# A change to a kernel

A Trainium2 kernel in Tile. Each change is traced through the code before it is run; then its result is given, and at the end why.

## The inputs

From the reference program:

~~~python
kernel_name = 'mk_conv_seq_d2_conv_nchw256_6d8f5b'
~~~

The reference program's inputs, by name, type and shape:

~~~text
x: float32 [4, 256, 64, 64]
L0_conv_wq: float32 [32, 256]
L0_conv_bq: float32 [32]
L0_conv_wk: float32 [32, 256]
L0_conv_bk: float32 [32]
L0_conv_wv: float32 [256, 256]
L0_conv_bv: float32 [256]
L0_conv_gamma: float32 [1]
L1_conv_gn1_w: float32 [256]
L1_conv_gn1_b: float32 [256]
L1_conv_f_w: float32 [96, 256]
L1_conv_f_b: float32 [96]
L1_conv_v_w: float32 [96, 256]
L1_conv_v_b: float32 [96]
L1_conv_proj_w: float32 [256, 96]
L1_conv_proj_b: float32 [256]
L1_conv_sim_alpha: float32 []
L1_conv_sim_beta: float32 []
L1_conv_ls1: float32 [256]
L1_conv_gn2_w: float32 [256]
L1_conv_gn2_b: float32 [256]
L1_conv_mlp_w1: float32 [1024, 256]
L1_conv_mlp_b1: float32 [1024]
L1_conv_mlp_w2: float32 [256, 1024]
L1_conv_mlp_b2: float32 [256]
L1_conv_ls2: float32 [256]
L1_conv_dw_w: float32 [256]
L1_conv_dw_g: float32 [256]
L1_conv_dw_b: float32 [256]
L1_conv_dw_m: float32 [256]
L1_conv_dw_v: float32 [256]
L1_conv_pw_w: float32 [256, 256]
L1_conv_pw_g: float32 [256]
L1_conv_pw_b: float32 [256]
L1_conv_pw_m: float32 [256]
L1_conv_pw_v: float32 [256]
~~~

## The kernel

This version passes the check below. Parts that the changes do not touch are left out, as marked.

~~~python
from contextlib import ExitStack
import concourse.bass as bass
import concourse.tile as tile
from concourse import mybir
from concourse.masks import make_identity
from concourse._compat import with_exitstack
F32 = mybir.dt.float32
AF = mybir.ActivationFunctionType
ALU = mybir.AluOpType
AX = mybir.AxisListType
P = 128
B, C, H, W = 4, 256, 64, 64
N = H * W
KC = C // P
NB = 512
NBLK = N // NB
XT = 1024
D = 32
HEADS, HD = 4, 24
ED = HEADS * HD
HID = 4 * C
GN_EPS = 1e-5
BN_EPS = 1e-3
L2_EPS = 1e-12
RG, GRP = 4, N // NB
LEAD, SLOTS = 9, 10
PC = [
# ... lines 28 to 30 left out
PV = {"b1": 0, "f_b": 8, "bq": 9, "bk": 10, "alpha": 11, "beta": 12, "gamma": 13}
NPV = 14
K_H4, K_H64, K_BD, K_POOL = 0, 4, 68, 164
NK = 676
# ... lines 35 to 52 left out
):
    nc = tc.nc
    PSUM = bass.MemoryType.PSUM
    const = ctx.enter_context(tc.tile_pool(name="const", bufs=1))
    big = ctx.enter_context(tc.tile_pool(name="big", bufs=1))
    spool = ctx.enter_context(tc.tile_pool(name="spool", bufs=N // XT + SLOTS))
    work = ctx.enter_context(tc.tile_pool(name="work", bufs=2))
    small = ctx.enter_context(tc.tile_pool(name="small", bufs=2))
    ps_s = ctx.enter_context(tc.tile_pool(name="ps_s", bufs=2, space=PSUM))
    ps_a = ctx.enter_context(tc.tile_pool(name="ps_a", bufs=1, space=PSUM))
    ps_m = ctx.enter_context(tc.tile_pool(name="ps_m", bufs=2, space=PSUM))
    def load_x(b, t):
        xb = x[b].rearrange("(k p) h w -> p k (h w)", p=P)
        xt = spool.tile([P, KC, XT], F32, tag="s", name=f"x_{b}_{t}")
        for k in range(KC):
            nc.sync.dma_start(out=xt[:, k, :], in_=xb[:, k, t * XT : (t + 1) * XT])
        return xt
    def loaded(name, ap, shape):
        t = const.tile(shape, F32, name=name)
        nc.sync.dma_start(out=t, in_=ap)
        return t
    wqk_s = const.tile([P, KC, 2, D], F32, name="wqk_s")
# ... lines 75 to 77 left out
    bqk_s = const.tile([P, 2], F32, name="bqk_s")
# ... lines 79 to 84 left out
    gbv = const.tile([P, KC], F32, name="gbv")
# ... lines 86 to 89 left out
    pool_w = const.tile([P, 8, 32], F32, name="pool_w")
# ... lines 91 to 94 left out
    wfv_l = spool.tile([P, KC, 2 * ED], F32, tag="s", name="wfv_l")
    nc.sync.dma_start(out=wfv_l, in_=wfv.rearrange("(k p) m -> p k m", p=P))
    mix = const.tile([P, KC, 2, 2 * ED + 32], F32, name="mix")
    for f in range(2):
        nc.gpsimd.tensor_copy(mix[:, :, f, 16 : 16 + 2 * ED], wfv_l)
    fvb = const.tile([P, 2 * ED], F32, name="fvb")
    nc.sync.dma_start(out=fvb[:, ED:], in_=v_b.partition_broadcast(P))
    wproj_s = const.tile([ED + 1, C], F32, name="wproj_s")
# ... lines 103 to 105 left out
    w1_s = loaded("w1_s", w1.rearrange("(k p) m -> p k m", p=P), [P, KC, HID])
    w2_s = loaded("w2_s", w2.rearrange("(k p) m -> p k m", p=P), [P, HID // P, C])
    wpw_s = loaded("wpw_s", wpw.rearrange("(k p) m -> p k m", p=P), [P, KC, C])
    ident = const.tile([P, P], F32, name="ident")
    make_identity(nc, ident)
    ones = const.tile([P, P], F32, name="ones")
    nc.gpsimd.memset(ones, 1.0)
    avg = const.tile([P, P], F32, name="avg")
    nc.gpsimd.memset(avg, 1.0 / P)
    left = const.tile([P, P], F32, name="left")
    nc.vector.tensor_tensor(left, ident, avg, ALU.subtract)
    rank = const.tile([P, 4], F32, name="rank")
    for m in range(4):
        nc.gpsimd.memset(rank[:, m : m + 1], 4.0 - m)
    def par(name, k=None):
        i = PC.index(name)
        return pc_s[:, :, i] if k is None else pc_s[:, k, i : i + 1]
    def pvc(name, p=P, off=0):
        i = PV[name] + off
        return pv_s[:p, i : i + 1]
    def rsqrt(dst, src, eps, meanwhile=lambda: None):
        nc.vector.tensor_scalar(dst, src, eps, None, ALU.add)
        nc.scalar.activation(dst, dst, AF.Sqrt)
        meanwhile()
        nc.vector.reciprocal(dst, dst)
    dw_d = const.tile([P, KC], F32, name="dw_d")
    dw_e = const.tile([P, KC], F32, name="dw_e")
    pw_s = const.tile([P, KC], F32, name="pw_s")
    pw_e = const.tile([P, KC], F32, name="pw_e")
    lsb1 = const.tile([P, KC], F32, name="lsb1")
    ab = const.tile([P, 2], F32, name="ab")
    fb_w = const.tile([ED, P], F32, name="fb_w")
    wf_t = const.tile([ED, C], F32, name="wf_t")
    W_A, W_CD = w1_s[:, 0, : HID // 2], w1_s[:, 0, HID // 2 :]
    W_B, W_D = w1_s[:, 1, : HID // 2], w1_s[:, 1, HID // 2 :]
    def derived():
        for s, e, g, v, m, b_ in (
            (dw_d, dw_e, "dw_g", "dw_v", "dw_m", "dw_b"),
            (pw_s, pw_e, "pw_g", "pw_v", "pw_m", "pw_b"),
        ):
            rsqrt(s, par(v), BN_EPS)
            nc.vector.tensor_tensor(s, s, par(g), ALU.mult)
            nc.vector.tensor_tensor(e, s, par(m), ALU.mult)
            nc.vector.tensor_tensor(e, par(b_), e, ALU.subtract)
        nc.vector.tensor_tensor(dw_d, dw_d, par("dw_w"), ALU.mult)
        nc.vector.tensor_tensor(lsb1, par("ls2"), par("mlp_b2"), ALU.mult)
        nc.vector.tensor_tensor(lsb1, lsb1, dw_d, ALU.mult)
        nc.vector.tensor_tensor(dw_e, dw_e, lsb1, ALU.add)
        nc.gpsimd.tensor_tensor(W_CD, W_CD, W_D, ALU.add)
        nc.gpsimd.tensor_scalar(W_D, W_D, -1.0, None, ALU.mult)
        nc.vector.tensor_scalar(gbv, gbv, pvc("gamma"), None, ALU.mult)
        nc.vector.tensor_scalar(ab, pv_s[:, PV["alpha"] : PV["alpha"] + 2], 0.5, None, ALU.mult)
        tps = ps_m.tile([P, NB], F32, tag="m", name="wf_p")
        for k in range(KC):
            nc.tensor.transpose(
                tps[:ED, k * P : (k + 1) * P], mix[:, k, 0, 16 : 16 + ED], ident
            )
        nc.tensor.matmul(tps[:, C : C + ED], fb_w, ident[:ED, :ED], start=True, stop=True)
        nc.vector.tensor_copy(wf_t, tps[:ED, :C])
        nc.vector.tensor_copy(fvb[:, :ED], tps[:, C : C + ED])
    probe = const.tile([P, 1], F32, name="probe")
    nc.gpsimd.memset(probe, 1.0)
    def table(f):
        nc.scalar.activation(probe, probe, f)
    def group_norm(b, which, stats, fill, meanwhile=lambda: None):
        nm = f"{which}_{b}"
        mv = small.tile([P, 2], F32, tag="mv", name=f"mv_{nm}")
        nc.vector.bn_aggr(mv, stats.rearrange("p i s -> p (i s)"))
        ps1 = ps_a.tile([P, NB], F32, tag="a0", name=f"gnm_{nm}")
        nc.tensor.matmul(ps1[:, 0:1], left, mv[:, 0:1], start=True, stop=True)
        nc.tensor.matmul(ps1[:, 1:2], avg, mv[:, 0:1], start=True, stop=True)
        fill(1)
        dv = small.tile([P, 2], F32, tag="dv", name=f"dv_{nm}")
        nc.vector.tensor_copy(dv, ps1[:, 0:2])
        nc.vector.scalar_tensor_tensor(
            mv[:, 1:2], dv[:, 0:1], dv[:, 0:1], mv[:, 1:2], ALU.mult, ALU.add
        )
        nc.vector.tensor_scalar(dv[:, 1:2], dv[:, 1:2], -1.0, None, ALU.mult)
        ps2 = ps_a.tile([P, NB], F32, tag="a1", name=f"gnv_{nm}")
        nc.tensor.matmul(ps2[:, 0:1], avg, mv[:, 1:2], start=True, stop=True)
        rstd = small.tile([P, 1], F32, tag="rstd", name=f"rstd_{nm}")
        rsqrt(rstd, ps2[:, 0:1], GN_EPS, meanwhile)
        fill(3 if which == "gn1" else 1)
        if which == "gn2":
            table(AF.Gelu_apprx_tanh)
        ga = small.tile([P, KC], F32, tag="ga", name=f"ga_{nm}")
        gb = small.tile([P, KC], F32, tag="gb", name=f"gb_{nm}")
        nc.vector.tensor_scalar(ga, par(f"{which}_w"), rstd, None, ALU.mult)
        nc.vector.scalar_tensor_tensor(gb, ga, dv[:, 1:2], par(f"{which}_b"), ALU.mult, ALU.add)
        return ga, gb
    def block(tiles, k, nb):
        o = (nb % 2) * NB
        return tiles[nb // 2][:, k, o : o + NB]
    class Parts:
        pass
    def attention(b, xs):
        own = {}
        stats = small.tile([P, 2 * NBLK, 6], F32, tag="stats", name=f"st1_{b}")
        cells = small.tile([P, KC, NBLK, 4], F32, tag="cells", name=f"cells_{b}")
        qs, slots, mxs, accs, tops, rdens, ts = {}, {}, {}, {}, {}, {}, {}
        def k_half(i):
            if i == 0:
                own["k"] = big.tile([P, GRP, P], F32, tag="k", name=f"k_{b}")
            ps = ps_m.tile([P, 2, 2, P], F32, tag="m", name=f"kp_{b}_{i}")
            for t in range(2):
                for k in range(KC):
                    for r in range(RG):
                        nc.tensor.matmul(
                            ps[r * D : (r + 1) * D, t],
                            wqk_s[:, k, 1],
                            xs[2 * i + t][:, k].rearrange("p (g r n) -> p r g n", g=2, r=RG)[:, r],
                            start=(k == 0),
                            stop=(k == KC - 1),
                        )
            nc.scalar.activation(
                own["k"][:, 4 * i : 4 * i + 4, :].rearrange("p (t g) n -> p t g n", t=2),
                ps,
                AF.Identity,
                bias=bqk_s[:, 1:2],
            )
        vps = {}
        def v_half(i):
            if i == 0:
                own["v"] = big.tile([P, N // P, C], F32, tag="v", name=f"v_{b}")
            if i % 2 == 0:
                vps[0] = ps_m.tile([P, 2, C], F32, tag="m", name=f"vp_{b}_{i // 2}")
# ... lines 232 to 242 left out
        def v_pair(i):
            v_half(2 * i)
            v_half(2 * i + 1)
        def q_four(i):
            ps = ps_m.tile([P, NB], F32, tag="m", name=f"qp_{b}_{i}")
            for k in range(KC):
                for r in range(RG):
                    nc.tensor.matmul(
                        ps[r * D : (r + 1) * D],
                        wqk_s[:, k, 0],
                        block(xs, k, 4 * i + r),
                        start=(k == 0),
                        stop=(k == KC - 1),
                    )
            own["q"] = work.tile([P, NB], F32, tag="q4", bufs=1, name=f"q4_{b}_{i}")
            nc.scalar.activation(own["q"], ps, AF.Identity, bias=bqk_s[:, 0:1])
        def q_block(nb, dma=nc.scalar):
            qs[nb] = work.tile([P, NB], F32, tag="q", name=f"q_{b}_{nb}")
            r = nb % 4
            for g in range(RG):
                dma.dma_start(
                    out=qs[nb][g * D : (g + 1) * D], in_=own["q"][r * D : (r + 1) * D]
                )
        def score(u, hooks=None, later=None):
            nb, g = divmod(u, GRP)
            q_s, k_s = qs[nb], own["k"]
            s = slots[u] = spool.tile([P, RG, NB], F32, tag="s", name=f"s_{b}_{u}")
            halves = [
                ps_s.tile([P, 2, NB], F32, tag="s", name=f"sc_{b}_{u}_{h}") for h in range(2)
            ]
            for r in range(RG):
                rows = slice(r * D, (r + 1) * D)
                nc.tensor.matmul(
                    halves[r // 2][:, r % 2, :], k_s[rows, g, :], q_s[rows, :], start=True, stop=True
                )
            if g == 0:
                tops[nb] = work.tile([P, 2, NB], F32, tag="top", bufs=1, name=f"top_{b}_{nb}")
            top = tops[nb]
            if hooks is not None:
                nc.scalar.copy(s[:, 0:2, :], halves[0])
                hooks.append(lambda: nc.scalar.copy(s[:, 2:4, :], halves[1]))
                for h in range(1 if g == 0 else 0, 2):
                    for i in range(2):
                        later.append(
                            lambda h=h, i=i: nc.vector.tensor_tensor(
                                top[:, i], s[:, i] if g == 0 else top[:, i], s[:, 2 * h + i], ALU.max
                            )
                        )
                return
            nc.scalar.copy(s[:, 0:2, :], halves[0])
            if g == 0:
                nc.vector.tensor_tensor(top, halves[1], s[:, 0:2, :], ALU.max)
            else:
                nc.vector.tensor_tensor(top, halves[1], top, ALU.max)
            nc.scalar.copy(s[:, 2:4, :], halves[1])
            if g:
                nc.vector.tensor_tensor(top, halves[0], top, ALU.max)
        def fold(nb):
            top = tops[nb]
            nc.vector.tensor_tensor(top[:, 0], top[:, 0], top[:, 1], ALU.max)
        def across(nb, tag="w", bufs=3):
            top = tops.pop(nb)
            tp = ps_m.tile([P, 4, P], F32, tag="m", name=f"tt_{b}_{nb}")
            for j in range(4):
                nc.tensor.transpose(tp[:, j, :], top[:, 0, j * P : (j + 1) * P], ident)
            mx = small.tile([P, 4], F32, tag="mx", name=f"mx_{b}_{nb}")
            nc.vector.tensor_reduce(mx, tp, AX.X, ALU.max)
            dg = work.tile([P, 4, P], F32, tag=tag, bufs=bufs, name=f"dg_{b}_{nb}")
            nc.vector.tensor_tensor(
                dg,
                ident.unsqueeze(1).to_broadcast([P, 4, P]),
                mx.unsqueeze(2).to_broadcast([P, 4, P]),
                ALU.mult,
            )
            return dg
        def spread(nb, dg):
            mxs[nb] = ps_m.tile([P, NB], F32, tag="m", name=f"mb_{b}_{nb}")
            nc.tensor.matmul(
                mxs[nb], ones, dg.rearrange("p j n -> p (j n)"), start=True, stop=True
            )
        def exps(u):
            nb, g = divmod(u, GRP)
            s = slots[u]
            if g == 0:
                accs[nb] = work.tile([P, 2, NB], F32, tag="acc", bufs=1, name=f"acc_{b}_{nb}")
            acc = accs[nb]
            for h in range(2):
                sh = s[:, 2 * h : 2 * h + 2, :]
                nc.vector.tensor_tensor(
                    sh, sh, mxs[nb].unsqueeze(1).to_broadcast([P, 2, NB]), ALU.subtract
                )
                nc.scalar.activation(sh, sh, AF.Exp)
            if g == 0:
                nc.gpsimd.tensor_tensor(acc, s[:, 0:2], s[:, 2:4], ALU.add)
            else:
                for h in range(2):
                    nc.gpsimd.tensor_tensor(acc, acc, s[:, 2 * h : 2 * h + 2], ALU.add)
        def weigh(u, av, quarter):
            g = u % GRP
            for c in range(KC):
                nc.tensor.matmul(
                    av[c],
                    own["v"][:, RG * g + quarter, c * P : (c + 1) * P],
                    slots[u][:, quarter, :],
                    start=(g == 0 and quarter == 0),
                    stop=(g == GRP - 1 and quarter == RG - 1),
                )
        def gather(nb):
            acc = accs.pop(nb)
            rdens[nb] = work.tile([P, NB], F32, tag="rden", bufs=1, name=f"rden_{b}_{nb}")
            nc.gpsimd.tensor_tensor(rdens[nb], acc[:, 0], acc[:, 1], ALU.add)
        def clear(nb, av):
            ts[nb] = work.tile([P, KC, NB], F32, tag="t", bufs=1, name=f"t_{b}_{nb}")
            nc.scalar.activation(ts[nb][:, 0], av[0], AF.Identity, scale=pvc("gamma"))
            nc.vector.tensor_scalar(ts[nb][:, 1], av[1], pvc("gamma"), None, ALU.mult)
        def total(nb):
            den = ps_m.tile([P, NB], F32, tag="m", name=f"den_{b}_{nb}")
            nc.tensor.matmul(den, ones, rdens[nb], start=True, stop=True)
            nc.scalar.copy(rdens[nb], den)
        def inverse(nb, pieces):
            for i in pieces:
                r = rdens[nb][:, i * P : (i + 1) * P]
                nc.vector.reciprocal(r, r)
        def add(nb):
            t_s, rden = ts.pop(nb), rdens.pop(nb)
            nc.gpsimd.tensor_tensor(
                t_s, t_s, rden.unsqueeze(1).to_broadcast([P, KC, NB]), ALU.mult
            )
            o = (nb % 2) * NB
            yb = xs[nb // 2][:, :, o : o + NB]
            nc.gpsimd.tensor_tensor(yb, yb, t_s, ALU.add)
        def seen(nb):
            for c in range(KC):
                nc.vector.bn_stats(stats[:, 2 * nb + c, :], block(xs, c, nb))
        def pooled(nb):
            o = (nb % 2) * NB
            nc.vector.tensor_reduce(
                cells[:, :, nb, :],
                xs[nb // 2][:, :, o : o + NB].rearrange("p k (h a w) -> p k a h w", h=8, a=4),
                AX.XY,
                ALU.add,
            )
        units = NBLK * GRP
        half = {}
        def alone():
            nc.vector.tensor_scalar(fb_w, ones[:ED], pvc("f_b", ED), None, ALU.mult)
            k_half(0)
            q_four(0)
            q_block(0, nc.gpsimd)
            q_block(1, nc.gpsimd)
            for i in range(4):
                v_pair(i)
            for u in range(GRP):
                if u == RG - 1:
                    k_half(1)
                hooks, maxima = [], []
                score(u, hooks, maxima)
                for f in hooks + maxima:
                    f()
                v_pair(u + 4)
            fold(0)
            for i in range(GRP + 4, GRP + 6):
                v_pair(i)
            half["dg"] = across(0)
            v_pair(GRP + 6)
            spread(0, half["dg"])
            v_pair(GRP + 7)
            exps(0)
            score(GRP)
        def maximum():
            half["dg"] = across(0, "rden", 1)
        def first():
            spread(0, half["dg"])
        at = {(u, 0): u + LEAD for u in range(units - LEAD)}
        if b:
            for i in range(6):
                del at[i, 0]
            at.update({divmod(3 * i + 2, RG): GRP + i for i in range(7)})
        def due(u, quarter):
            p = at.get((u, quarter))
            if p is not None:
                score(p)
                if p % GRP == GRP - 1:
                    fold(p // GRP)
        def weighting(ahead, fill, early):
            dg, av = None, None
            biased = {u: (i // KC, i % KC) for i, u in enumerate((3, 4, 5, 6, 20, 28, 36, 44))}
            for u in range(units):
                nb, g = divmod(u, GRP)
                more = nb + 1 < NBLK
                if g == 0:
                    av = [
                        ps_a.tile([P, NB], F32, tag=f"a{c}", name=f"av{c}_{b}_{nb}")
# ... lines 436 to 487 left out
            den = ps_m.tile([P, NB], F32, tag="m", name=f"den_{b}_{nb}")
# ... lines 489 to 497 left out
            t_s = work.tile([P, KC, NB], F32, tag="t", bufs=1, name=f"t_{b}_{nb}")
            rec = t_s[:, 1, :P]
            nc.vector.reciprocal(rec, den[:, :P])
            inv = ps_m.tile([P, NB], F32, tag="m", name=f"inv_{b}_{nb}")
            for j in range(4):
# ... lines 503 to 508 left out
                )
            rden = rdens[nb]
            nc.scalar.copy(rden, inv)
            fill(6)
            for c in range(KC):
                yb = block(xs, c, nb)
                nc.vector.tensor_tensor(t_s[:, c], av[c], rden, ALU.mult)
                nc.vector.scalar_tensor_tensor(
                    yb, t_s[:, c], pvc("gamma"), yb, ALU.mult, ALU.add
                )
            seen(nb)
            return stats, cells, lambda: pooled(nb)
        parts = Parts()
        parts.xs, parts.alone, parts.weighting = xs, alone, weighting
        parts.score, parts.fold, parts.q_block = score, fold, q_block
        parts.maximum, parts.first, parts.exps = maximum, first, exps
        parts.projections = [lambda i=i: v_half(i) for i in range(N // P)]
        parts.projections[26:26] = [lambda: k_half(0), lambda: q_four(0), lambda: k_half(1)]
        return parts
    h64_q = h64[:ED].rearrange("p (q h m) -> p q h m", q=4, h=HEADS)
    def cluster(b, ys, stats, cells, rest, fill):
        pool = small.tile([P, KC, 4, 4], F32, tag="pool", bufs=1, name=f"pool_{b}")
        def pooling():
            rest()
            rows = cells.rearrange("p k (r two) a -> p k r two a", two=2)
            nc.vector.tensor_tensor(pool, rows[:, :, :, 0], rows[:, :, :, 1], ALU.add)
            nc.vector.tensor_scalar(pool, pool, 1.0 / 256, None, ALU.mult)
        ga, gb = group_norm(b, "gn1", stats, fill, pooling)
        xns = {}
        def norm(nb):
            xns[nb] = xn = work.tile(
                [P, KC, NB], F32, tag=("t", "acc")[nb % 2], bufs=1, name=f"xn1_{b}_{nb}"
            )
            for k in range(KC):
                dst = xn[:, k, :].rearrange("p (f h w) -> p f h w", f=2, h=8)
                src = block(ys, k, nb).rearrange("p (h f w) -> p f h w", h=8, f=2)
                a, s = ga[:, k : k + 1], gb[:, k : k + 1]
                if nb < 2 and k == 0:
                    nc.vector.tensor_scalar(dst, src, a, s, ALU.mult, ALU.add)
                else:
                    nc.scalar.activation(dst, src, AF.Identity, scale=a, bias=s)
        for k in range(KC):
            nc.vector.tensor_scalar(
                pool[:, k], pool[:, k], ga[:, k : k + 1], gb[:, k : k + 1], ALU.mult, ALU.add
            )
        pcen = ps_a.tile([P, NB], F32, tag="a0", name=f"pcen_{b}")
# ... lines 555 to 562 left out
        cen = small.tile([P, 2, 2, 2, 2], F32, tag="cen", bufs=1, name=f"cen_{b}")
# ... lines 564 to 572 left out
        scr = work.tile([P, 2 * NB], F32, tag="top", bufs=1, name=f"scr_{b}")
# ... lines 574 to 588 left out
        wc = ps_a.tile([P, 4, 64], F32, tag="a1", name=f"wc_{b}")
        lens = ps_a.tile([P, NB], F32, tag="a0", name=f"len_{b}")
        nc.tensor.matmul(lens[:, :64], ones[:ED], cbd[:ED, 1], start=True, stop=True)
        for k in range(KC):
            nc.tensor.matmul(
                wc[:, k, :], wf_t[:, k * P : (k + 1) * P], cbd[:ED, 0], start=True, stop=True
            )
        nc.tensor.matmul(wc[:, 2, :], fb_w, cbd[:ED, 0], start=True, stop=True)
        rsqrt(crn, lens[:, :64], L2_EPS)
        crn_f = crn.rearrange("p (a f s) -> p f a s", a=2, f=2)
        for f, o in enumerate((0, 16 + 2 * ED)):
            nc.vector.tensor_tensor(
                mix[:, :, :, o : o + 16],
# ... lines 602 to 605 left out
        dot_b = small.tile([P, 64], F32, tag="dotb", bufs=1, name=f"dotb_{b}")
        nc.vector.tensor_tensor(dot_b, wc[:, 2], crn, ALU.mult)
        norm(1)
        fill(1)
        vf = [
            spool.tile([P, 2, 4, 2 * ED], F32, tag="s", name=f"vf_{b}_{i}") for i in range(4)
        ]
        prns = [small.tile([P, 64], F32, tag="prn", name=f"prn_{b}_{f}") for f in range(2)]
        sgs = [work.tile([P, NB // 2], F32, tag="w", bufs=3, name=f"sg_{b}_{f}") for f in range(2)]
        sim = spool.tile([P, 8, 4, 32], F32, tag="s", name=f"sim_{b}")
        nc.gpsimd.memset(sim[:, :, :, 16:], 0.0)
        nc.gpsimd.memset(sim[:, :, :, 16:17], 1.0)
        def folded(t):
            return t.rearrange("p (q j s) -> p q j s", q=2, j=8)
        def quad(t):
            return t.rearrange("p (c m) -> p c m", m=4)
        def over_m(t):
            return t.unsqueeze(2).to_broadcast([P, 64, 4])
        def similar(f, meanwhile=lambda: None):
            sg = sgs[f]
            rsqrt(prns[f], prns[f], L2_EPS, meanwhile)
            nc.vector.tensor_tensor(quad(sg), quad(sg), over_m(prns[f]), ALU.mult)
            nc.scalar.activation(sg, sg, AF.Tanh, scale=ab[:, 0:1], bias=ab[:, 1:2])
            if f == 0:
                table(AF.Sqrt)
        def largest(f):
            sg, o, best = sgs[f], oh[:, f * 256 : (f + 1) * 256], bests[f]
            nc.vector.tensor_scalar(sg, sg, 0.5, 0.5, ALU.mult, ALU.add)
            nc.vector.tensor_reduce(best, quad(sg), AX.X, ALU.max)
            nc.vector.tensor_tensor(quad(o), quad(sg), over_m(best), ALU.is_equal)
            nc.vector.tensor_tensor(
                quad(o), quad(o), rank.unsqueeze(1).to_broadcast([P, 64, 4]), ALU.mult
            )
        def weights(f):
            sg, o, best = sgs[f], oh[:, f * 256 : (f + 1) * 256], bests[f]
            nc.vector.tensor_reduce(best, quad(o), AX.X, ALU.max)
            nc.vector.tensor_tensor(quad(o), quad(o), over_m(best), ALU.is_equal)
            own = slice(2 * f, 2 * f + 2)
            s = sim[:, :, own, :16].rearrange("p j q s -> p q j s")
            nc.vector.tensor_tensor(s, folded(sg), folded(o), ALU.mult)
        later = {6: lambda: similar(0), 7: lambda: (largest(0), weights(0))}
        def heads(nb):
            fh, o = nb // 4, nb % 4
            f = vf[nb // 2][:, nb % 2, :, :ED]
            (nc.gpsimd if nb < NBLK - 1 else nc.vector).tensor_tensor(f, f, f, ALU.mult)
            nc.vector.tensor_reduce(
                prns[fh].rearrange("p (q j h) -> p q j h", q=2, j=8)[:, :, 2 * o : 2 * o + 2],
                f.rearrange("p (g j) (h e) -> p g j h e", g=2, h=HEADS),
                AX.X,
                ALU.add,
            )
        for nb in range(NBLK):
# ... lines 658 to 663 left out
            ps = ps_s.tile([P, 2, 2, C], F32, tag="s", name=f"fv_{b}_{nb}")
# ... lines 665 to 674 left out
            for g in range(2):
# ... lines 676 to 683 left out
                nc.vector.tensor_tensor(
                    folded(sgs[fh])[:, g, 2 * o : 2 * o + 2],
                    ps[:, g, :, d0 : d0 + 16],
                    dot_b[:, q * 16 : (q + 1) * 16].unsqueeze(1).to_broadcast([P, 2, 16]),
                    ALU.add,
                )
            if nb:
                heads(nb - 1)
        agg_p = ps_a.tile([P, NB], F32, tag="a0", name=f"agg_{b}")
        def summed(w, first):
            for j in range(8):
                for q in range(4):
                    nc.tensor.matmul(
                        agg_p[q * 32 : (q + 1) * 32, :ED],
                        w(j, q),
                        vf[2 * (q // 2) + j // 4][:, (j // 2) % 2, 2 * (q % 2) + j % 2, ED:],
                        start=(first and j == 0),
                        stop=(not first and j == 7),
                    )
        fill(2)
        summed(lambda j, q: pool_w[:, j], True)
        heads(NBLK - 1)
        similar(1, lambda: fill(2))
        fill(3)
        table(AF.Sqrt)
        largest(1)
        weights(1)
        cnt_p = ps_a.tile([P, NB], F32, tag="a1", name=f"cnt_{b}")
        ohs = oh.rearrange("p (q j s) -> p q j s", q=4, j=8)
        for j in range(8):
            nc.tensor.matmul(
                cnt_p[:ED, :64].rearrange("p (q s) -> p q s", q=4),
                ones[:, :ED],
# ... lines 717 to 719 left out
            )
        summed(lambda j, q: sim[:, j, q, :], False)
        nc.scalar.copy(sums, agg_p[:, :ED])
        nc.vector.tensor_scalar(rc[:ED], cnt_p[:ED, :64], 1.0, None, ALU.add)
        nc.vector.reciprocal(rc[:ED], rc[:ED])
        nc.vector.tensor_tensor(rc[:ED], rc[:ED], h64[:ED], ALU.mult)
        sim_t = work.tile([P, 2, NB], F32, tag="t", bufs=1, name=f"simt_{b}")
        def turned(hb):
            tp = ps_s.tile([P, 2, NB], F32, tag="s", name=f"tp_{b}_{hb}")[:, 0, :]
            for j in range(4):
                nc.tensor.transpose(
                    tp[:, j * P : (j + 1) * P],
                    sim[:, 4 * hb + j].rearrange("p q s -> p (q s)"),
                    ident,
                )
            nc.scalar.copy(sim_t[:, hb], tp)
        turned(0)
        aggt = ps_a.tile([P, NB], F32, tag="a1", name=f"aggt_{b}")
# ... lines 738 to 747 left out
        gp = ps_a.tile([P, NB], F32, tag="a0", name=f"gp_{b}")
# ... lines 749 to 755 left out
        g_s = work.tile([P, C], F32, tag="acc", bufs=1, name=f"g_{b}")
        nc.scalar.copy(g_s, gp[:, :C])
        fill(1)
        stats2 = small.tile([P, 2 * NBLK, 6], F32, tag="stats", name=f"st2_{b}")
        pieces = {}
        def seen(hb, c):
            for q in range(4):
                nc.vector.bn_stats(stats2[:, 4 * q + 2 * hb + c, :], pieces[hb, c, q])
        def products(hb, c, qs):
            if c == 0:
                two = [
                    ps_s.tile([P, 2, NB], F32, tag="s", name=f"op_{b}_{hb}_{c}_{f}")
# ... lines 768 to 770 left out
            else:
                ops = {
                    q: ps_a.tile([P, NB], F32, tag=f"a{q % 2}", name=f"op_{b}_{hb}_{c}_{q}")
                    for q in qs
                }
            for q in qs:
                rows = slice(q * 32, (q + 1) * 32)
                nc.tensor.matmul(
                    ops[q],
                    g_s[rows, c * P : (c + 1) * P],
                    sim_t[rows, hb, :],
                    start=True,
                    stop=True,
                )
            for q in qs:
                y = pieces[hb, c, q] = ys[2 * (q // 2) + hb][:, c, :].rearrange(
                    "p (h f w) -> p f h w", h=16, f=2
                )[:, q % 2]
                if c == 0:
                    nc.vector.scalar_tensor_tensor(
                        y,
                        ops[q].rearrange("p (h w) -> p h w", h=16),
                        par("ls1", c),
                        y,
                        ALU.mult,
                        ALU.add,
                    )
                else:
                    add = work.tile([P, NB], F32, tag="w", bufs=3, name=f"cl_{b}_{hb}_{q}")
                    nc.scalar.activation(add, ops[q], AF.Identity, scale=par("ls1", c))
                    nc.gpsimd.tensor_tensor(
                        y, add.rearrange("p (h w) -> p h w", h=16), y, ALU.add
                    )
        products(0, 0, range(4))
        products(0, 1, (0, 1))
        seen(0, 0)
        fill(2)
        products(0, 1, (2, 3))
        fill(2)
        products(1, 0, range(4))
        products(1, 1, (0, 1))
        fill(2)
        products(1, 1, (2, 3))
        seen(0, 1)
        seen(1, 0)
        seen(1, 1)
        fill(5)
        return stats2
    def mlp(b, ys, stats2, fill, nxt):
        w_bcd, w_bac, w_abcd = (
            work.tile([P, HID // 2], F32, tag="w", bufs=3, name=f"{n}_{b}")
            for n in ("w_bcd", "w_bac", "w_abcd")
        )
        nc.gpsimd.tensor_tensor(w_abcd, W_CD, W_A, ALU.subtract)
        nc.gpsimd.tensor_tensor(w_bac, w_abcd, W_D, ALU.add)
        nc.gpsimd.tensor_tensor(w_bcd, W_B, w_abcd, ALU.subtract)
        ga, gb = group_norm(b, "gn2", stats2, fill)
        fill(N)
        ob = out[b].rearrange("(k p) h w -> p k (h w)", p=P)
        pairs = {}
        HB = NB // 2
        def norm(nb, eng):
            pairs[nb] = pr = spool.tile([P, 2, KC, NB], F32, tag="s", name=f"xn2_{b}_{nb}")
            def scaled(k):
                nc.vector.tensor_scalar(
                    pr[:, 0, k, :],
                    block(ys, k, nb),
                    ga[:, k : k + 1],
                    gb[:, k : k + 1],
                    ALU.mult,
                    ALU.add,
                )
            e, f, g, h = quarters(pr[:, 0])
            t2, t4, t3, _ = quarters(pr[:, 1])
            scaled(0)
            eng.tensor_tensor(f, f, e, ALU.subtract)
            scaled(1)
            eng.tensor_tensor(t2, h, f, ALU.subtract)
            eng.tensor_tensor(t3, e, t2, ALU.subtract)
            eng.tensor_tensor(t4, t2, g, ALU.subtract)
        def quarters(t):
            return t[:, 0, :HB], t[:, 0, HB:], t[:, 1, :HB], t[:, 1, HB:]
        def last(nb):
            zs = pairs.pop(nb)
            ps = ps_s.tile([P, 2, NB], F32, tag="s", name=f"pw_{b}_{nb}")
            for c in range(KC):
                for k in range(KC):
                    nc.tensor.matmul(
                        ps[:, c, :],
                        wpw_s[:, k, c * P : (c + 1) * P],
                        zs[:, 1, k, :],
                        start=(k == 0),
                        stop=(k == KC - 1),
                    )
            def out_c(c):
                o_s = zs[:, 0, c, :]
                nc.scalar.activation(
                    o_s, ps[:, c, :], AF.Relu, scale=pw_s[:, c : c + 1], bias=pw_e[:, c : c + 1]
                )
                nc.sync.dma_start(out=ob[:, c, nb * NB : (nb + 1) * NB], in_=o_s)
            for c in range(KC):
                hooks.append(lambda c=c: out_c(c))
# ... lines 873 to 876 left out
        def product(out, w, j, x):
            nc.tensor.matmul(out, w[:, j * P : (j + 1) * P], x, start=True, stop=True)
        def second(nb, acc, hs, j):
            for i in range(2):
                jj = j + HID // P // 2 * i
                for c in range(KC):
                    yield nc.tensor.matmul(
                        acc[c],
                        w2_s[:, jj, c * P : (c + 1) * P],
                        hs[:, i],
                        start=(j == 0 and i == 0),
                        stop=(j == HID // P // 2 - 1 and i == 1),
                    )
        def first(nb, j, todo):
            e, f, g, h = quarters(pairs[nb][:, 0])
            t2, t4, t3, _ = quarters(pairs[nb][:, 1])
            hs = work.tile([P, 2, NB], F32, tag=("t", "acc")[j % 2], bufs=1, name=f"hs_{b}_{nb}_{j}")
            h1, h2, h3, h4 = quarters(hs)
            u = ps_m.tile([P, NB], F32, tag="m", name=f"hu_{b}_{nb}_{j}")[:, :HB]
            p = ps_m.tile([P, NB], F32, tag="m", name=f"hp_{b}_{nb}_{j}")[:, :HB]
            q = ps_s.tile([P, 2, NB], F32, tag="s", name=f"hq_{b}_{nb}_{j}")[:, 0, :HB]
            act = AF.Gelu_apprx_tanh
            lo, hi = pvc("b1", P, j), pvc("b1", P, j + 4)
            def gelu(dst, src, bias):
                nc.scalar.activation(dst, src, act, bias=bias)
            def mo(n):
                for _ in range(n):
                    next(todo, None)
            def plus(dst, ps, term):
                nc.vector.tensor_tensor(dst, ps, term, ALU.add)
            product(p, W_A, j, e)
            nc.scalar.copy(h1, p)
            product(u, w_abcd, j, t2)
            plus(h2, u, h1)
            hook()
            rest(2 if nb == NBLK - 1 and j == 3 else 1)
            mo(1)
            product(q, W_CD, j, f)
            product(u, w_bac, j, t3)
            plus(h3, u, h2)
            product(p, W_B, j, g)
            plus(h4, q, h3)
            plus(h2, q, h2)
            gelu(h4, h4, hi)
            plus(h1, p, h1)
            gelu(h1, h1, lo)
            mo(1)
            product(u, W_D, j, t4)
            plus(h3, u, h3)
            gelu(h3, h3, hi)
            if nb == NBLK - 1 and j == 3:
                rest(1)
            mo(1)
            product(q, w_bcd, j, h)
            plus(h2, q, h2)
            gelu(h2, h2, lo)
            rest(1)
            mo(1)
            return hs
        def finish(nb, acc):
            def relu(c):
                nc.scalar.activation(
                    pairs[nb][:, 1, c, :],
                    block(ys, c, nb),
                    AF.Relu,
                    scale=dw_d[:, c : c + 1],
                    bias=dw_e[:, c : c + 1],
                )
            for c in range(KC):
                yb = block(ys, c, nb)
                nc.vector.scalar_tensor_tensor(
                    yb, acc[c], par("ls2", c), yb, ALU.mult, ALU.add
                )
                hooks.append(lambda c=c: relu(c))
        hooks, maxima = [], []
        def hook():
            while hooks:
                hooks.pop(0)()
        def rest(n):
            for _ in range(min(n, len(maxima))):
                maxima.pop(0)()
        acc, todo = None, iter(())
        for nb in range(NBLK):
            for j in range(4):
                hs = first(nb, j, todo)
                if j == 0:
                    if nb:
                        finish(nb - 1, acc)
                    acc = [
                        ps_a.tile([P, NB], F32, tag=f"a{c}", name=f"mo{c}_{b}_{nb}")
                        for c in range(KC)
                    ]
                if j == 1:
                    if nb:
                        last(nb - 1)
                    if nb + 1 < NBLK:
                        norm(nb + 1, nc.gpsimd)
                if j == 2 and nxt:
                    nxt.score(nb, hooks, maxima)
                todo = second(nb, acc, hs, j)
        for _ in range(2):
            next(todo)
        if nxt:
            nxt.fold(0)
            nxt.maximum()
        table(AF.Exp)
        for _ in todo:
            pass
        if nxt:
            nxt.first()
        finish(NBLK - 1, acc)
        hook()
        if nxt:
            nxt.exps(0)
        last(NBLK - 1)
        hook()
    def filler(todo):
        def fill(n):
            for _ in range(min(n, len(todo))):
                todo.pop(0)()
        return fill
    with tc.manual_schedule():
        here = attention(0, xs0)
        here.alone()
        for b in range(B):
            xs1 = []
            nxt = attention(b + 1, xs1) if b + 1 < B else None
            def ahead():
                if nxt and len(xs1) < N // XT:
                    xs1.append(load_x(b + 1, len(xs1)))
            fill = filler(list(nxt.projections) if nxt else [])
            stats, cells, rest = here.weighting(ahead, fill, (lambda: None) if b else derived)
            stats2 = cluster(b, here.xs, stats, cells, rest, fill)
            mlp(b, here.xs, stats2, fill, nxt)
            here = nxt
def _laid_out(i):
    import numpy as np
    f = np.float32
    def T(a):
        return np.ascontiguousarray(np.asarray(a).T)
    l0 = {k[len("L0_conv_") :]: np.asarray(v) for k, v in i.items() if k.startswith("L0_conv_")}
    l1 = {k[len("L1_conv_") :]: np.asarray(v) for k, v in i.items() if k.startswith("L1_conv_")}
    wqk = np.zeros((C, 2, P), f)
    pv = np.zeros((P, NPV), f)
    for r in (0, 64):
        wqk[:, 0, r : r + D] = l0["wq"].T
        wqk[:, 1, r : r + D] = l0["wk"].T
        pv[r : r + D, PV["bq"]] = l0["bq"]
        pv[r : r + D, PV["bk"]] = l0["bk"]
        pv[r + D, PV["bk"]] = 1.0
    pv[:, 0:8] = l1["mlp_b1"].reshape(HID // P, P).T
    pv[:ED, PV["f_b"]] = l1["f_b"]
    pv[:, PV["alpha"]] = l1["sim_alpha"]
    pv[:, PV["beta"]] = l1["sim_beta"]
    pv[:, PV["gamma"]] = l0["gamma"][0]
    cst = np.zeros((P, NK), f)
    head = np.arange(ED) // HD
    h4 = (head[:, None] == np.arange(HEADS)[None, :]).astype(f)
    cst[:ED, K_H4 : K_H4 + HEADS] = h4
    cst[:ED, K_H64 : K_H64 + 64] = np.tile(np.repeat(h4, 4, axis=1), (1, 4))
    cst[:ED, K_BD : K_BD + ED] = head[:, None] == head[None, :]
    pw = (np.arange(P) % 32) // 16
    ph = (np.arange(32) % 8) // 4
    m = 2 * ph[None, :] + pw[:, None]
    pool = (m[:, :, None, None] == np.arange(4)) / f(256)
    cst[:, K_POOL : K_POOL + NB] = np.broadcast_to(pool, (P, 32, HEADS, 4)).reshape(P, NB)
    return {
        "x": np.ascontiguousarray(i["x"]),
        "wqk": wqk,
        "wv": T(l0["wv"]),
        "wfv": np.concatenate([T(l1["f_w"]), T(l1["v_w"])], axis=1),
        "wproj": T(l1["proj_w"]),
        "w1": T(l1["mlp_w1"]),
        "w2": T(l1["mlp_w2"]),
        "wpw": T(l1["pw_w"]),
        "pc": np.stack([l1[n] for n in PC], axis=1),
        "pv": pv,
        "bv": np.ascontiguousarray(l0["bv"]),
        "v_b": np.ascontiguousarray(l1["v_b"]),
        "consts": cst,
    }
def kernel(**inputs):
# ... lines 1059 to 1062 left out
    for name, a in _laid_out(inputs).items():
        arrays[f"in_{name}"] = a
        args.append(
            nc.dram_tensor(f"in_{name}", a.shape, mybir.dt.from_np(a.dtype), kind="ExternalInput").ap()
        )
    args.append(nc.dram_tensor("out_0", (B, C, H, W), F32, kind="ExternalOutput").ap())
# ... lines 1069 to 1073 left out
~~~

## The check

Each version is built for the chip and then run in the instruction-level simulator with its race detector on. The run must end, and the outputs must be finite and agree with the reference within bounds. A version can fail by a data race, a semaphore race, a deadlock, NaN or inf, wrong values, a read of memory that it has not written, or a refusal by the build. The simulator fills memory that was never written with NaN and refuses most reads of bytes that still belong to an earlier tile. Tile gives a tile its slot at its first write; tiles of one tag take their slots in the order in which the code first writes them, while other ready work may be reordered; a deadlock over slots is found when the kernel is built. The race detector takes semaphore waits and drains, with what follows from them, as order. Queue order serves between TensorE's matmuls and transposes, except in the row-tile case below; on another engine it does not order a compute instruction's write after an earlier compute instruction's read, whatever the distance. It also counts as data races, when nothing orders them, two engines on one PSUM bank and 32-partition quadrant, reads included; two matmuls from different row tiles of one tiling mode into one bank and quadrant; and two Pool instructions in which different Q7 cores both read or both write the same 16 partitions, the cores being counted from each operand's start partition. A wait on an engine's compute instruction covers its earlier compute instructions. Most reads of SBUF or PSUM bytes last written under another tensor's name are refused, padding included.

## Change 1, to the kernel above

~~~diff
--- before.py
+++ after.py
@@ -163,6 +163,7 @@
         nc.tensor.matmul(tps[:, C : C + ED], fb_w, ident[:ED, :ED], start=True, stop=True)
         nc.vector.tensor_copy(wf_t, tps[:ED, :C])
         nc.vector.tensor_copy(fvb[:, :ED], tps[:, C : C + ED])
+    gab = const.tile([P, 2 * KC], F32, name="gab")
     probe = const.tile([P, 1], F32, name="probe")
     nc.gpsimd.memset(probe, 1.0)
     def table(f):
@@ -300,14 +301,14 @@
         def fold(nb):
             top = tops[nb]
             nc.vector.tensor_tensor(top[:, 0], top[:, 0], top[:, 1], ALU.max)
-        def across(nb, tag="w", bufs=3):
+        def across(nb, tag="w2"):
             top = tops.pop(nb)
             tp = ps_m.tile([P, 4, P], F32, tag="m", name=f"tt_{b}_{nb}")
             for j in range(4):
                 nc.tensor.transpose(tp[:, j, :], top[:, 0, j * P : (j + 1) * P], ident)
             mx = small.tile([P, 4], F32, tag="mx", name=f"mx_{b}_{nb}")
             nc.vector.tensor_reduce(mx, tp, AX.X, ALU.max)
-            dg = work.tile([P, 4, P], F32, tag=tag, bufs=bufs, name=f"dg_{b}_{nb}")
+            dg = work.tile([P, 4, P], F32, tag=tag, bufs=1, name=f"dg_{b}_{nb}")
             nc.vector.tensor_tensor(
                 dg,
                 ident.unsqueeze(1).to_broadcast([P, 4, P]),
@@ -410,7 +411,7 @@
             exps(0)
             score(GRP)
         def maximum():
-            half["dg"] = across(0, "rden", 1)
+            half["dg"] = across(0, "rden")
         def first():
             spread(0, half["dg"])
         at = {(u, 0): u + LEAD for u in range(units - LEAD)}
@@ -526,7 +527,7 @@
         parts.projections[26:26] = [lambda: k_half(0), lambda: q_four(0), lambda: k_half(1)]
         return parts
     h64_q = h64[:ED].rearrange("p (q h m) -> p q h m", q=4, h=HEADS)
-    def cluster(b, ys, stats, cells, rest, fill):
+    def cluster(b, ys, stats, cells, rest, fill, gelu):
         pool = small.tile([P, KC, 4, 4], F32, tag="pool", bufs=1, name=f"pool_{b}")
         def pooling():
             rest()
@@ -611,7 +612,9 @@
             spool.tile([P, 2, 4, 2 * ED], F32, tag="s", name=f"vf_{b}_{i}") for i in range(4)
         ]
         prns = [small.tile([P, 64], F32, tag="prn", name=f"prn_{b}_{f}") for f in range(2)]
-        sgs = [work.tile([P, NB // 2], F32, tag="w", bufs=3, name=f"sg_{b}_{f}") for f in range(2)]
+        sgs = [
+            work.tile([P, NB // 2], F32, tag=f"w{f}", bufs=1, name=f"sg_{b}_{f}") for f in range(2)
+        ]
         sim = spool.tile([P, 8, 4, 32], F32, tag="s", name=f"sim_{b}")
         nc.gpsimd.memset(sim[:, :, :, 16:], 0.0)
         nc.gpsimd.memset(sim[:, :, :, 16:17], 1.0)
@@ -624,9 +627,11 @@
         def similar(f, meanwhile=lambda: None):
             sg = sgs[f]
             rsqrt(prns[f], prns[f], L2_EPS, meanwhile)
+            table(AF.Gelu_apprx_tanh)
             nc.vector.tensor_tensor(quad(sg), quad(sg), over_m(prns[f]), ALU.mult)
             nc.scalar.activation(sg, sg, AF.Tanh, scale=ab[:, 0:1], bias=ab[:, 1:2])
             if f == 0:
+                gelu(0)
                 table(AF.Sqrt)
         def largest(f):
             sg, o, best = sgs[f], oh[:, f * 256 : (f + 1) * 256], bests[f]
@@ -704,6 +709,7 @@
         summed(lambda j, q: pool_w[:, j], True)
         heads(NBLK - 1)
         similar(1, lambda: fill(2))
+        gelu(1)
         fill(3)
         table(AF.Sqrt)
         largest(1)
@@ -796,7 +802,9 @@
                         ALU.add,
                     )
                 else:
-                    add = work.tile([P, NB], F32, tag="w", bufs=3, name=f"cl_{b}_{hb}_{q}")
+                    add = work.tile(
+                        [P, NB], F32, tag=f"w{(4 * hb + q) % 3}", bufs=1, name=f"cl_{b}_{hb}_{q}"
+                    )
                     nc.scalar.activation(add, ops[q], AF.Identity, scale=par("ls1", c))
                     nc.gpsimd.tensor_tensor(
                         y, add.rearrange("p (h w) -> p h w", h=16), y, ALU.add
@@ -816,10 +824,94 @@
         seen(1, 1)
         fill(5)
         return stats2
-    def mlp(b, ys, stats2, fill, nxt):
+    def late_block(b, y, gab):
+        nb = NBLK - 1
+        ob = out[b].rearrange("(k p) h w -> p k (h w)", p=P)
+        held = {}
+        def begin():
+            held["x"] = spool.tile([P, 2, KC, NB], F32, tag="s", name=f"xl_{b}")
+            held["y"] = spool.tile([P, 2, KC, NB], F32, tag="s", name=f"yl_{b}")
+            for k in range(KC):
+                nc.gpsimd.tensor_copy(held["y"][:, 0, k], y[k])
+                nc.scalar.activation(
+                    held["x"][:, 0, k],
+                    y[k],
+                    AF.Identity,
+                    scale=gab[:, k : k + 1],
+                    bias=gab[:, KC + k : KC + k + 1],
+                )
+            x = held["x"]
+            nc.gpsimd.tensor_tensor(x[:, 1, 0], x[:, 0, 0], x[:, 0, 1], ALU.subtract)
+        def hidden(j):
+            return held["h", j // 4][:, j % 4]
+        def first(j, k):
+            if k == 0:
+                if j % 4 == 0:
+                    held["h", j // 4] = spool.tile([P, 4, NB], F32, tag="s", name=f"hl_{b}_{j}")
+                held["p"] = ps_m.tile([P, NB], F32, tag="m", name=f"hlp_{b}_{j}")
+            x = held["x"]
+            nc.tensor.matmul(
+                held["p"],
+                w1_s[:, k, j * P : (j + 1) * P],
+                x[:, 1, 0] if k and j >= 4 else x[:, 0, k],
+                start=(k == 0),
+                stop=(k == KC - 1),
+            )
+            if k:
+                nc.scalar.activation(hidden(j), held["p"], AF.Identity, bias=pvc("b1", P, j))
+        def gelu(i):
+            for j in range(4 * i, 4 * i + 4):
+                nc.scalar.activation(hidden(j), hidden(j), AF.Gelu_apprx_tanh)
+        def second(j, c):
+            if j == 0:
+                held["a", c] = ps_m.tile([P, NB], F32, tag="m", name=f"mol_{b}_{c}")
+            nc.tensor.matmul(
+                held["a", c],
+                w2_s[:, j, c * P : (c + 1) * P],
+                hidden(j),
+                start=(j == 0),
+                stop=(j == HID // P - 1),
+            )
+            if j == HID // P - 1:
+                t = work.tile([P, NB], F32, tag=f"w{c}", bufs=1, name=f"tl_{b}_{c}")
+                nc.scalar.activation(t, held["a", c], AF.Identity, scale=par("ls2", c))
+                nc.gpsimd.tensor_tensor(held["y"][:, 0, c], held["y"][:, 0, c], t, ALU.add)
+                nc.scalar.activation(
+                    held["x"][:, 1, c],
+                    held["y"][:, 0, c],
+                    AF.Relu,
+                    scale=dw_d[:, c : c + 1],
+                    bias=dw_e[:, c : c + 1],
+                )
+        def last(c, k):
+            if k == 0:
+                held["p"] = ps_m.tile([P, NB], F32, tag="m", name=f"pwl_{b}_{c}")
+            x = held["x"]
+            nc.tensor.matmul(
+                held["p"],
+                wpw_s[:, k, c * P : (c + 1) * P],
+                x[:, 1, k],
+                start=(k == 0),
+                stop=(k == KC - 1),
+            )
+            if k:
+                nc.scalar.activation(
+                    x[:, 0, c],
+                    held["p"],
+                    AF.Relu,
+                    scale=pw_s[:, c : c + 1],
+                    bias=pw_e[:, c : c + 1],
+                )
+                nc.sync.dma_start(out=ob[:, c, nb * NB : (nb + 1) * NB], in_=x[:, 0, c])
+        todo = [lambda j=j, k=k: first(j, k) for j in range(8) for k in range(KC)]
+        todo += [lambda j=j, c=c: second(j, c) for j in range(8) for c in range(KC)]
+        todo += [lambda: None]
+        todo += [lambda c=c, k=k: last(c, k) for c in range(KC) for k in range(KC)]
+        return begin, todo, gelu
+    def mlp(b, ys, stats2, fill, nxt, blocks):
         w_bcd, w_bac, w_abcd = (
-            work.tile([P, HID // 2], F32, tag="w", bufs=3, name=f"{n}_{b}")
-            for n in ("w_bcd", "w_bac", "w_abcd")
+            work.tile([P, HID // 2], F32, tag=f"w{i}", bufs=1, name=f"{n}_{b}")
+            for i, n in enumerate(("w_bcd", "w_bac", "w_abcd"))
         )
         nc.gpsimd.tensor_tensor(w_abcd, W_CD, W_A, ALU.subtract)
         nc.gpsimd.tensor_tensor(w_bac, w_abcd, W_D, ALU.add)
@@ -909,7 +1001,7 @@
             product(u, w_abcd, j, t2)
             plus(h2, u, h1)
             hook()
-            rest(2 if nb == NBLK - 1 and j == 3 else 1)
+            rest(2 if nb == blocks - 1 and j == 3 else 1)
             mo(1)
             product(q, W_CD, j, f)
             product(u, w_bac, j, t3)
@@ -924,7 +1016,7 @@
             product(u, W_D, j, t4)
             plus(h3, u, h3)
             gelu(h3, h3, hi)
-            if nb == NBLK - 1 and j == 3:
+            if nb == blocks - 1 and j == 3:
                 rest(1)
             mo(1)
             product(q, w_bcd, j, h)
@@ -956,7 +1048,11 @@
             for _ in range(min(n, len(maxima))):
                 maxima.pop(0)()
         acc, todo = None, iter(())
-        for nb in range(NBLK):
+        if blocks == NBLK:
+            at = {(u, 2): u for u in range(GRP)}
+        else:
+            at = {(u, 2): u for u in range(5)} | {(5, 0): 5, (5, 3): 6, (6, 2): 7}
+        for nb in range(blocks):
             for j in range(4):
                 hs = first(nb, j, todo)
                 if j == 0:
@@ -969,10 +1065,10 @@
                 if j == 1:
                     if nb:
                         last(nb - 1)
-                    if nb + 1 < NBLK:
+                    if nb + 1 < blocks:
                         norm(nb + 1, nc.gpsimd)
-                if j == 2 and nxt:
-                    nxt.score(nb, hooks, maxima)
+                if nxt and (nb, j) in at:
+                    nxt.score(at[nb, j], hooks, maxima)
                 todo = second(nb, acc, hs, j)
         for _ in range(2):
             next(todo)
@@ -984,12 +1080,20 @@
             pass
         if nxt:
             nxt.first()
-        finish(NBLK - 1, acc)
+        finish(blocks - 1, acc)
         hook()
         if nxt:
             nxt.exps(0)
-        last(NBLK - 1)
+        last(blocks - 1)
         hook()
+        if blocks < NBLK:
+            y = []
+            for k in range(KC):
+                y.append(work.tile([P, NB], F32, tag=f"w{k}", bufs=1, name=f"y_{b}_{k}"))
+                nc.gpsimd.tensor_copy(y[k], block(ys, k, NBLK - 1))
+            nc.gpsimd.tensor_copy(gab[:, :KC], ga)
+            nc.gpsimd.tensor_copy(gab[:, KC:], gb)
+            return late_block(b, y, gab)
     def filler(todo):
         def fill(n):
             for _ in range(min(n, len(todo))):
@@ -998,16 +1102,20 @@
     with tc.manual_schedule():
         here = attention(0, xs0)
         here.alone()
+        late = None
         for b in range(B):
-            xs1 = []
+            xs1, begun = [], []
             nxt = attention(b + 1, xs1) if b + 1 < B else None
             def ahead():
                 if nxt and len(xs1) < N // XT:
                     xs1.append(load_x(b + 1, len(xs1)))
-            fill = filler(list(nxt.projections) if nxt else [])
+                elif late and not begun:
+                    begun.append(begin())
+            begin, todo, gelu = late or (None, list(nxt.projections) if nxt else [], lambda i: None)
+            fill = filler(todo)
             stats, cells, rest = here.weighting(ahead, fill, (lambda: None) if b else derived)
-            stats2 = cluster(b, here.xs, stats, cells, rest, fill)
-            mlp(b, here.xs, stats2, fill, nxt)
+            stats2 = cluster(b, here.xs, stats, cells, rest, fill, gelu)
+            late = mlp(b, here.xs, stats2, fill, nxt, NBLK - (b == B - 2))
             here = nxt
 def _laid_out(i):
     import numpy as np
~~~

### Trace

1. Hunks in order:
 - `gab`: const tile, 16 bytes per partition.
 - `across`: tag `w2` or `rden`, both with one buffer.
 - `cluster`: new argument `gelu`; `sgs` on tags `w0`, `w1`.
 - `similar`: adds `table(AF.Gelu_apprx_tanh)` and `gelu(0)`; `gelu(1)` comes after `similar(1, ...)`.
 - `add` in `products`: tags `w0` to `w2`.
 - `late_block`: four `spool` tiles (`xl`, `yl`, two `hl`), `ps_m` tiles, tags `w0`, `w1`.
 - `mlp`: `blocks`; weights on `w0` to `w2`; new score table `at`; tail copies to `y` and `gab`.
 - Driver: `late`, `begun`; image 2 runs 7 blocks.

2. Work tags. Before, tag `w` had 3 buffers of 2 KiB. Now three tags have one each, so space is unchanged but for `gab`. `y_2_0` and `y_2_1` sit on `w0` and `w1` from the end of `mlp(2)` until `begin()` in image 3's weighting. In that span `across` uses `w2`. The next printed `w0` user is `sg_3_0`, in `cluster`, after `begin`. No conflict appears in the printed lines; the weighting body is left out.

3. Is the arithmetic of `late_block` right? `derived` leaves W_CD = C + D and W_D = -D. For `j >= 4`, `first` forms (C+D)x0 + (-D)(x0 - x1) = C x0 + D x1. For `j < 4` it is A x0 + B x1. The `mlp_b2` term is already folded into `dw_e` by `lsb1`. Scale `ls2`, add `y`, Relu with `dw_d`/`dw_e`, then `wpw_s`: the same formula as `finish` and `last`. Closed.

4. Operands. GpSimd works on SBUF only, `y`, `t`, `held["x"]`, `held["y"]` and `gab` among it. PSUM is read only by ScalarE. The Trainium skill's PSUM page forbids GpSimd there, and none of the new GpSimd lines names a PSUM tile.

5. Who writes `hidden(j)` before `gelu`? `gelu(0)` needs 8 items of `todo`, and printed fills before it give 6 + 1 + 3 + 1 = 11. `gelu(1)` needs 16 items, and printed fills add 2 and 2, giving 15. `cluster` has left-out lines that may fill more, so this stays open and is not counted as a fault.

6. `spool` slots in the passing code. `bufs=N // XT + SLOTS` is 4 + 10 = 14. During `mlp(b)` with a next image the live tag-`s` tiles are 4 of `xs1`, the remaining `ys` tiles (two blocks each), the score tiles, and the pairs. Old schedule, `score(nb)` at j = 2:
 - (5,2): 4 + 2 + 6 scores + pairs 5, 6 = 14.
 - (6,1): `norm(7)` with pairs 5, 6, 7: 4 + 1 + 6 + 3 = 14.
 - (6,2): 4 + 1 + 7 + 2 = 14.
 - (7,2): 4 + 1 + 8 + 1 = 14.
 The count meets the limit exactly and never passes it, which supports the accounting.

7. The new schedule for image 2: `{(u, 2): u for u in range(5)} | {(5, 0): 5, (5, 3): 6, (6, 2): 7}`.
 - (0,2): 4 + 4 + 1 + 2 = 11.
 - (4,2): 4 + 2 + 5 + 2 = 13.
 - (5,0): `finish(4)` has run; ys tiles 2 and 3 remain; pairs 4 and 5 are live, since `last(4)` comes at j = 1. With score 5: 4 + 2 + 6 + 2 = 14. All are taken.
 - (5,1): `last(4)` issues its matmuls but only appends `out_c` to `hooks`, then `norm(6, nc.gpsimd)` first-writes a new pair with VectorE's `scaled(0)`. This is the fifteenth. The slot it can get is pair 4's, released after the `out_c` DMAs, which are emitted by `hook()` in `first(5, 2)`, later in the code.

8. Can the wait at (5,1) be met? ACT must reach `out_c(4)`. Before it in `first(5, 2)` ACT has `nc.scalar.copy(h1, p)`, which needs only PE and an `hs` slot whose readers were issued in `first(5, 1)`. `plus(h2, u, h1)` sits behind `scaled(0)` on VectorE but ACT's hook does not read it. So across engines this wait can clear, if the builder permits a release emitted later.

9. (5,3): after that, the live tiles are 4 of `xs1`, ys tiles 2 and 3, pairs 5 and 6, scores 0 to 5: 14. `score(6)` first-writes its tile with `nc.scalar.copy(s[:, 0:2, :], halves[0])` on ACT. That is again a fifteenth. Which tile can be released?
 - ys tile 2 holds block 5. Its last readers are `finish(5)` at (6,0) and `relu(5)`, an ACT instruction hooked there and emitted in `first(6, 1)`.
 - Pair 5 is needed by `first(6, 0)`'s predecessor work and by `relu(5)`, `last(5)` and `out_c(5)`, later still.
 - Pair 6 is needed through block 6. Scores 0 to 5 and `xs1` belong to the next image, and ys tile 3 holds blocks 6 and 7.
 Every candidate release needs an ACT instruction that stands after the waiting ACT copy. ACT's queue is strict FIFO by the skill's TensorE page, so under code order the copy waits on `relu(5)` and `relu(5)` waits behind the copy: a cycle.

10. Could reordering undo it? `tc.manual_schedule()` wraps all of this, so code order is the intended order. PSUM adds pressure: `halves` takes both `ps_s` slots, drained only by that copy and its hooked partner, while `first(6, 0)` needs a `ps_s` slot for `q`, ahead of the `mo(1)` that follows it on PE. The matmuls that complete block 5's `acc` are interleaved behind that product, and `finish(5)` needs them. Under code order on PE and ACT nothing breaks the cycle.

11. (6,2): 4 + 1 + 8 + 1 = 14, which fits, so the fault lies at (5,1) and (5,3) only. Images 0 and 1 keep `blocks == NBLK` and the old placement.

12. The driver: `late` is None until `mlp(2)` returns, so `begin` is called only in image 3. There `xl`, `yl` and two `hl` tiles replace the four loads that `ahead` made before, and the slot count there is the earlier one.

13. Weighing: the arithmetic and tags hold in the printed lines; the count of fills before `gelu(1)` is open. The slot count is one over the limit at (5,3), with the releaser behind the waiter on the same queue. That is met at build time, before any value is computed. The forecast is a deadlock over `spool` slots.

Verdict before the run: it deadlocks (chance of passing: 17 in 100).

### Result

The version deadlocked.

~~~text
DeadlockException: Deadlock detected!
Tile s_3_6_10827 (needed by I-10834, InstTensorCopy from kernel.py::283) is waiting for a slot of tag 's' of pool 'spool' (bufs=14); all of that tag's slots are held by s_3_0_10073, s_3_1_10215, s_3_2_10358, s_3_3_10501, s_3_4_10644, s_3_5_10715, x_2_2_5741, x_2_3_5760, x_3_0_9263, x_3_1_9282, x_3_2_9301, x_3_3_9320, xn2_2_5_10606, xn2_2_6_10760.
Tile hq_2_6_0_10838 (needed by I-10846, InstMatmult from kernel.py::970) is waiting for a slot of tag 's' of pool 'ps_s' (bufs=2); all of that tag's slots are held by sc_3_6_0_10828, sc_3_6_1_10829.
If the tiles on a line above must be live at the same time, raise bufs= for their tag or give some of them another tag.
  line 1177, in kernel: with tile.TileContext(nc) as tc:
~~~

## Trying a fix

Step 9 found it: `s_3_6` is its ACT-written fifteenth tile at (5,3), `x_2_2` waits for `relu(5)`, and `hq_2_6_0` is step 10's PSUM wait. At (6,1) score 6 follows `relu(5)`, yet must precede `last(5)` in `ps_s`; `rest` must then drain two leftover maxima.

~~~diff
--- before.py
+++ after.py
@@ -1052,5 +1052,5 @@
             at = {(u, 2): u for u in range(GRP)}
         else:
-            at = {(u, 2): u for u in range(5)} | {(5, 0): 5, (5, 3): 6, (6, 2): 7}
+            at = {(u, 2): u for u in range(5)} | {(5, 0): 5, (6, 1): 6, (6, 2): 7}
         for nb in range(blocks):
             for j in range(4):
@@ -1063,4 +1063,6 @@
                         for c in range(KC)
                     ]
+                if nxt and (nb, j) in at:
+                    nxt.score(at[nb, j], hooks, maxima)
                 if j == 1:
                     if nb:
@@ -1068,10 +1070,9 @@
                     if nb + 1 < blocks:
                         norm(nb + 1, nc.gpsimd)
-                if nxt and (nb, j) in at:
-                    nxt.score(at[nb, j], hooks, maxima)
                 todo = second(nb, acc, hs, j)
         for _ in range(2):
             next(todo)
         if nxt:
+            rest(N)
             nxt.fold(0)
             nxt.maximum()
~~~

After `first(6, 1)`, `relu(5)` stands ahead of score 6, so `x_2_2` can go: 4 + 1 + 2 + 7 = 14. `last(5)` follows in the `ps_s` slot drained by the inline copy. Score 7 takes pair 5's slot after `out_c(5)`, again 14. `rest(N)` drains the two remaining maxima and is empty elsewhere. The risk is image 3: the fill count before `gelu(1)` and the `w0`, `w1` tiles rest on left-out lines. Chance of passing: 77 in 100.

The patched version passed the check.

The pass confirms the cure: score 6 gets its slot, and images 2 and 3 agree with the reference in the simulator (the patched version was not run on a chip). The rest of the change stays. Given up are two positions for score 6, from (5,3) to (6,1), and the spreading of the last two maxima. The move ahead of `last` and `rest(N)` were not tested alone. The doubt about left-out lines was a risk and did not come true.

## Why change 1 failed

The rule: under `tc.manual_schedule()` a tile's first write that finds its tag's slots full must not stand on its queue ahead of the instruction whose completion frees a slot for it, or hold up, through other queues or slots, what that instruction needs. Here both hold, with in-order ACT and a limit of `N // XT + SLOTS` slots. Before the change score 6 stood at (6,2), behind `relu(5)` and the `out_c(5)` hooks, with 4 + 1 + 7 + 2 = 14 tiles at most.

On a chip. The build stops while the instructions are being ordered, so no program exists and nothing reaches a chip.

The trace in hindsight. The forecast was right. Step 9 decided it, and step 10 gave the second line of the message.

Step 11 is false in "the fault lies at (5,1) and (5,3) only". At (5,1) the wait clears, as step 8 argued: pair 6 holds a slot in the message. The fault lies at (5,3) alone.

Step 5's printed counts, 11 and 15, are right. The patched version keeps those lines and passes, so left-out lines likely fill at least one more item before `gelu(1)`, and the doubt closes. Step 2 left the weighting body open; the same pass closes it.

The comparison in step 12 holds only against images 0 to 2. In image 3 `nxt` is None, so `ahead` loaded nothing there before the change, and the four tiles come on top of that image's old count.

To carry over. When a change moves a tile's first write earlier under a manual schedule, count the tag's live tiles at that point and check whether the instruction that frees a slot stands behind the waiter, also through the PSUM slots that the waiter drains. When a repair moves it later again, check that the work it queues is still drained before its result is read.
